# Two chained cross-attention layers with image tokens, pipelined over batch pairs

A Trainium2 kernel in Tile, and a series of changes to it. Each change is traced through the code, then its result is given.

The kernel handles the batches in pairs; each pair has `NU` = 10 units, five per half, and step `g` of one static loop runs a unit of the first layer together with a unit of the second layer that lags by `LAG` = 13 steps. The tensor engine computes scores, transposes and projections into three PSUM pools (`psc` with one four-bank tile, `ptr` and `pms` with two one-bank tiles each), while the scalar, vector and GpSimd engines evacuate, normalise and combine them. `fillers(k, p)` spreads loads, projections and image-token work over the ten steps in four lists, and `held`, `early`, `middle` and `later` defer work to later points or steps. Data dependencies and slot waits follow the order of the code, and `keep_order` adds ordering edges between instructions of the same engine. After the last pair the loop runs on for `LAG + 12` steps, counted by `idle`, to drain the pipeline.

## The inputs

The reference program's inputs, by name, type and shape:

~~~text
x: float32 [64, 256, 320]
ctx_2048: float32 [64, 77, 512]
fside_S_0: float32 [256]
L0_xattn_Wq: float32 [320, 320]
L0_xattn_Wk: float32 [320, 512]
L0_xattn_Wv: float32 [320, 512]
L0_xattn_Wk_ip: float32 [320, 512]
L0_xattn_Wv_ip: float32 [320, 512]
L0_xattn_Wo: float32 [320, 320]
L0_xattn_bo: float32 [320]
L1_xattn_W_q: float32 [320, 320]
L1_xattn_W_k: float32 [512, 320]
L1_xattn_W_v: float32 [512, 320]
L1_xattn_W_k_ip: float32 [512, 320]
L1_xattn_W_v_ip: float32 [512, 320]
L1_xattn_W_out: float32 [320, 320]
L1_xattn_b_out: float32 [320]
~~~

## The kernel

This version passes the check below. Parts that the changes do not touch are left out, as marked.

~~~python
from contextlib import ExitStack
import concourse.bass as bass
import concourse.tile as tile
from concourse import mybir
from concourse.masks import make_identity
from concourse._compat import with_exitstack
F32 = mybir.dt.float32
AF = mybir.ActivationFunctionType
ALU = mybir.AluOpType
AX = mybir.AxisListType
PSUM = bass.MemoryType.PSUM
H = 20
D = 16
C = 320
E = 512
S = 256
T = 77
NIP = 4
TT = T - NIP
P = 128
KE = E // P
PAD = 32
CP = H * PAD
HALF = 64
GV = T + D + 1
M = 64
GR = GV - M
R0, R1 = T - M, TT - M
QR = 32
SLOTS = H + 4
UNITS = (((0, 0), (0, 1), (1, 0), (1, 1), (2, 0)), ((2, 0), (0, 0), (0, 1), (1, 0), (1, 1)))
BU = len(UNITS[0])
PLACES = (16, 0, 24, 8, 32)
HT = H - 4
NU = 2 * BU
LAG = NU + 3
SCALE = D**-0.5
SEM = 0.5
EPS = 1e-12
def keep_order(tc, first):
    before = {}
    kept = {mybir.EngineType.PE, mybir.EngineType.Activation, mybir.EngineType.DVE, mybir.EngineType.Pool}
    for n, ins in enumerate(list(tc.nc.cur_bb.bb.instructions)):
        if ins.engine not in kept and not (ins.engine == mybir.EngineType.SP and n < first):
            continue
        if ins.engine in before:
            tc.add_manual_dep(
# ... lines 48 to 53 left out
def tile_two_cross_attentions(ctx: ExitStack, tc: tile.TileContext, a: dict, out: bass.AP):
    nc = tc.nc
    x_in, c_in, cip_in = a["x"], a["ctx"], a["ctx_ip"]
    NB = x_in.shape[1] // S
    NP = NB // 2
    S2 = 2 * S
    const = ctx.enter_context(tc.tile_pool(name="const", bufs=1))
    big = ctx.enter_context(tc.tile_pool(name="big", bufs=2))
    sp = ctx.enter_context(tc.tile_pool(name="sp", bufs=2))
    small = ctx.enter_context(tc.tile_pool(name="small", bufs=4))
    psc = ctx.enter_context(tc.tile_pool(name="psc", bufs=1, space=PSUM))
    dram = ctx.enter_context(tc.tile_pool(name="dram", bufs=1, space=bass.MemoryType.DRAM))
    ptr = ctx.enter_context(tc.tile_pool(name="ptr", bufs=2, space=PSUM))
    pms = ctx.enter_context(tc.tile_pool(name="pms", bufs=2, space=PSUM))
    def load_chan(name, queue):
        w = const.tile([P, 4, C], F32, tag=name, name=name)
        nc.vector.memset(w[HALF:, 2, :], 0.0)
        nc.vector.memset(w[:HALF, 3, :], 0.0)
        queue.dma_start(w[:, :2, :], a[name][: 2 * P, :].rearrange("(i p) c -> p i c", p=P))
        for b in range(2):
            queue.dma_start(w[b * HALF : (b + 1) * HALF, 2 + b, :], a[name][2 * P :, :])
        return w
    def load_out(name, queue):
        w = const.tile([P, 4, C], F32, tag=name, name=name)
        nc.vector.memset(w[HALF:, 2, :], 0.0)
        nc.vector.memset(w[:HALF, 3, :], 0.0)
        rows = a[name].rearrange("(h d) c -> h d c", d=PAD)[:, :D, :]
        for i in range(2):
            queue.dma_start(w[:, i, :], rows[8 * i : 8 * i + 8])
        for b in range(2):
            queue.dma_start(w[b * HALF : (b + 1) * HALF, 2 + b, :], rows[HT:])
        return w
    def load_ctx_weight(name, queue, into=None):
        w = const.tile([P, KE, C], F32, tag=name, name=name) if into is None else into
        queue.dma_start(w, a[name].rearrange("(k p) c -> p k c", p=P))
        return w
    def load_bias(name, queue):
        w = const.tile([P, 3], F32, tag=name, name=name)
        queue.dma_start(w[:, :2], a[name][: 2 * P, :].rearrange("(i p) o -> p (i o)", p=P))
        for b in range(2):
            queue.dma_start(w[b * HALF : (b + 1) * HALF, 2:], a[name][2 * P :, :])
        return w
    cts, xts = {}, {}
    def load_context(p):
        ct = cts[p] = big.tile([P, KE, 2, T], F32, tag="ct", name=f"ct{p}", bufs=3)
        nc.sync.dma_start(
            ct.rearrange("p k b t -> p k (b t)"),
            c_in[:, 2 * p * T : 2 * (p + 1) * T].rearrange("(k p) t -> p k t", p=P),
        )
    def channels(tag, name, bufs):
        t = big.tile([P, 2 * S2 + S], F32, tag=tag, name=name, bufs=bufs)
        return t[:, : 2 * S2].rearrange("p (i t) -> p i t", i=2), t[:, 2 * S2 :]
    def load_x(p, queue=nc.sync):
        main, last = xts[p] = channels("x", f"x{p}", 4)
        t0 = p * S2
        queue.dma_start(main, x_in[: 2 * P, t0 : t0 + S2].rearrange("(i p) t -> p i t", p=P))
        for b in range(2):
            queue.dma_start(last[b * HALF : (b + 1) * HALF, :], x_in[2 * P :, t0 + b * S : t0 + (b + 1) * S])
    wv, wq, wo, bo = [None] * 2, [None] * 2, [None] * 2, [None] * 2
    cfs = {}
    def load_rows(i):
        r0 = i * P
        n = min(P, NB * T - r0)
        cf = cfs[i] = sp.tile([P, KE, P], F32, tag="cf", name=f"cf{i}")
        nc.sync.dma_start(cf[:, :, :n], c_in[:, r0 : r0 + n].rearrange("(k p) t -> p k t", p=P))
    def key_columns(l, c0, c1):
        return a[f"wk{l}"].rearrange("(k p) c -> p k c", p=P)[:, :, c0:c1]
    wk = [const.tile([P, KE, 2 * P], F32, tag=f"wk{l}", name=f"wk{l}") for l in range(2)]
    wk_last = const.tile([P, KE, P], F32, tag="wk_last", name="wk_last")
# ... lines 123 to 133 left out
    wkip = big.tile([P, KE, C], F32, tag="x", name="wkip", bufs=4)
    wvip = big.tile([P, KE, C], F32, tag="x", name="wvip", bufs=4)
    cip = big.tile([P, 2 * S2 + S], F32, tag="aT1", name="cip", bufs=1)
    cip = cip[:, : KE * NIP * NB].rearrange("p (k t) -> p k t", k=KE)
    smask = const.tile([P, 2], F32, tag="smask", name="smask")
# ... lines 139 to 152 left out
    ident = const.tile([P, P], F32, tag="ident", name="ident")
    make_identity(nc, ident)
    ones = const.tile([P, P], F32, tag="ones", name="ones")
    nc.vector.memset(ones, 1.0)
    def blocks(name, rows, n, width):
        m = const.tile([P, n], F32, tag=name, name=name)
# ... lines 159 to 174 left out
    rest1 = const.tile([P, 4, 2], F32, tag="rest1", name="rest1")
    nc.gpsimd.memset(rest1, 1.0)
    for sign in (1, -1):
        nc.gpsimd.affine_select(
            out=rest1, in_=rest1, pattern=[[-sign * QR, 4], [-sign * R1, 2]], compare_op=ALU.is_ge,
            fill=0.0, base=0 if sign > 0 else R1 - 1, channel_multiplier=sign,
        )
    for n in (2, 1):
        nc.gpsimd.tensor_add(rest1[:, :n], rest1[:, :n], rest1[:, n : 2 * n])
    rest1 = rest1[:, 0]
    gv = [const.tile([P, 3, 4, GV], F32, tag=f"gv{b}", name=f"gv{b}") for b in range(2)]
    gr = [const.tile([P, 3, 2, GR], F32, tag=f"gr{b}", name=f"gr{b}") for b in range(2)]
# ... lines 187 to 192 left out
    v_rest = [const.tile([P, C], F32, tag=f"v_rest{b}", name=f"v_rest{b}") for b in range(2)]
    g_rest = [const.tile([P, R0], F32, tag=f"g_rest{b}", name=f"g_rest{b}") for b in range(2)]
    for t in (*v_rest, *g_rest):
        nc.vector.memset(t, 0.0)
    parts1 = [const.tile([P, 5, 2, M], F32, tag=f"parts1{i}", name=f"parts1{i}") for i in range(3)]
    for t in parts1:
        nc.vector.memset(t[:, 4], 0.0)
    vip_rows = dram.tile([NIP * NB, C], F32, tag="vip_rows", name="vip_rows")
    v_rows = {}
    kipT = const.tile([P, 3, NIP * NB], F32, tag="kipT", name="kipT")
    rip = const.tile([P, NIP * NB], F32, tag="rip", name="rip")
    def image_keys(i):
        ps = pms.tile([P, 512], F32, tag="ms", name=f"kip_ps{i}")
        for k in range(KE):
            for r0, r1 in ((0, P),) if i < 2 else ((0, HALF), (HALF, P)):
                nc.tensor.matmul(
                    ps[r0:r1, : NIP * NB], wkip[:, k, i * P : min((i + 1) * P, C)], cip[:, k, :],
                    start=(k == 0), stop=(k == KE - 1),
                )
        nc.scalar.copy(kipT[:, i, :], ps[:, : NIP * NB])
    def image_rows():
        for r0 in range(0, NIP * NB, P):
            n = min(P, NIP * NB - r0)
            ps = pms.tile([P, 512], F32, tag="ms", name=f"vip_ps{r0}")
            for k in range(KE):
                nc.tensor.matmul(
                    ps[:n, :C], cip[:, k, r0 : r0 + n], wvip[:, k, :], start=(k == 0), stop=(k == KE - 1)
                )
            rows = small.tile([P, C], F32, tag="vm", name=f"vip_rows{r0}", bufs=1)
            nc.scalar.copy(rows[:n], ps[:n, :C])
            nc.sync.dma_start(vip_rows[r0 : r0 + n, :], rows[:n])
    def image_norms():
        sq = wkip.rearrange("p k c -> p (k c)")[:, : KE * NIP * NB].rearrange("p (k t) -> p k t", k=KE)
        nc.vector.tensor_mul(sq, cip, cip)
        ps = pms.tile([P, 512], F32, tag="ms", name="ss_ps")
        for k in range(KE):
            nc.tensor.matmul(ps[:, : NIP * NB], ones, sq[:, k, :], start=(k == 0), stop=(k == KE - 1))
        nc.vector.tensor_scalar_max(rip, ps[:, : NIP * NB], EPS * EPS)
        nc.scalar.activation(rip, rip, AF.Sqrt)
        nc.vector.reciprocal(rip, rip)
    kTs, kbds, qs, vips, aTs = {}, {}, {}, {}, {}
    def keys(l, p, i):
        nt = (T, TT)[l]
        if i == 0:
            kTs[l] = big.tile([P, 2, 2, T], F32, tag=f"kT{l}", name=f"kT{l}_{p}", bufs=1)
        ps = pms.tile([P, 512], F32, tag="ms", name=f"k_ps{l}_{p}_{i}")
        pv = ps[:, : 2 * nt].rearrange("p (b t) -> p b t", b=2)
        for k in range(KE):
            nc.tensor.matmul(
                pv, wk[l][:, k, i * P : (i + 1) * P], cts[p][:, k, :, :nt], start=(k == 0), stop=(k == KE - 1)
            )
        nc.scalar.copy(kTs[l][:, i, :, :nt], pv)
    def last_keys(p):
        ps = pms.tile([P, 512], F32, tag="ms", name=f"kl_ps{p}")
# ... lines 247 to 249 left out
        for l in range(2):
            nt = (T, TT)[l]
            kl = kls[l, p] = big.tile([P, 2, T], F32, tag=f"kl{l}", name=f"kl{l}_{p}", bufs=1 + l)
# ... lines 253 to 256 left out
    def place_image_keys(p):
        k = kipT[:, :, 2 * p * NIP : 2 * (p + 1) * NIP].rearrange("p i (b t) -> p i b t", b=2)
        nc.gpsimd.tensor_copy(kTs[1][:, :, :, TT:], k[:, :2])
        nc.gpsimd.tensor_copy(kls[1, p][:, :, TT:], k[:, 2])
    def keys_by_head(l, p, b):
        kbd = kbds[l, b] = big.tile([P, 3, 2, T], F32, tag=f"kbd{l}", name=f"kbd{l}_{p}_{b}")
        for i, k in ((slice(0, 2), kTs[l][:, :, b, :]), (slice(2, 3), kls[l, p][:, b : b + 1, :])):
            full = [P, k.shape[1], 2, T]
            nc.gpsimd.tensor_tensor(
                kbd[:, i], k.unsqueeze(2).broadcast_to(full),
                head_mask[:, :2].unsqueeze(1).unsqueeze(3).broadcast_to(full), ALU.mult,
            )
    stage = {}
    def value_rows(i, l):
        n = min(P, NB * T - i * P)
        if l == 0:
            stage[i] = sp.tile([P, 2, C], F32, tag="vs", name=f"vs{i}", bufs=1)
        ps = pms.tile([P, 512], F32, tag="ms", name=f"v_ps{l}_{i}")
# ... lines 275 to 277 left out
        if l:
            v_rows[i] = dram.tile([P, 2, C], F32, tag="v_rows", name=f"v_rows{i}", bufs=8)
# ... lines 280 to 282 left out
    def from_rows(to, l, p, b, t0, t1):
        r0 = (2 * p + b) * T
        at, end = r0 + t0, r0 + t1
        while at < end:
            i, r = divmod(at, P)
            n = min(P - r, end - at)
            o = at - r0 - t0
            nc.sync.dma_start(to[o : o + n, :], v_rows[i][r : r + n, l, :])
            at += n
    v0s = {}
    fetched = {}
    def values(l, p, b):
        nt = (T, TT)[l]
        rem = nt - M
        vm = small.tile([P, C], F32, tag="vm", name=f"vm{l}_{p}_{b}", bufs=1)
        vr = v_rest[b] if l else small.tile([8 * rem, C], F32, tag="vr", name=f"vr{p}_{b}", bufs=1)
        for e in range(2):
            from_rows(vm[e * M : (e + 1) * M, :], l, p, b, 0, M)
        for i in range(8):
            r = i // 2 * QR + i % 2 * rem if l else i * rem
            from_rows(vr[r : r + rem, :], l, p, b, M, nt)
        fetched[l] = (vm, vr)
    def place_values(l, p, b):
# ... lines 306 to 336 left out
        v0, vr0 = v0s[b] = (
            small.tile([P, H // 2, 2, D], F32, tag="v0", name=f"v0_{p}_{b}", bufs=2),
            small.tile([8 * rem, SLOTS, D], F32, tag="vr0", name=f"vr0_{p}_{b}", bufs=2),
# ... lines 340 to 356 left out
    def image_values(p, b):
        n, r0 = HT * NIP, (2 * p + b) * NIP
        vip = vips[p, b] = big.tile([n, 2 * P], F32, tag="vip", name=f"vip{p}_{b}", bufs=3)
        for h in range(HT):
            nc.sync.dma_start(vip[h * NIP : (h + 1) * NIP, :], vip_rows[r0 : r0 + NIP, : 2 * P])
    def place_image_values(p, b):
        n, vip = HT * NIP, vips[p, b]
        v = vip.rearrange("p (h d) -> p h d", d=D)
        nc.gpsimd.tensor_tensor(v, v, ip_mask[:n].unsqueeze(2).broadcast_to([n, HT, D]), ALU.mult)
    def last_image_values(p, b):
        r0 = (2 * p + b) * NIP
        v = vips[p, b, "last"] = small.tile([P, NIP, HALF], F32, tag="vlast", name=f"vlast{p}_{b}", bufs=1)
        nc.sync.dma_start(v, vip_rows[r0 : r0 + NIP, 2 * P :].unsqueeze(0).broadcast_to([P, NIP, HALF]))
    grams = {}
    def gram(p, b):
        ct = cts[p]
        ps = pms.tile([P, 512], F32, tag="ms", name=f"g_ps{p}_{b}")
# ... lines 374 to 376 left out
        g = small.tile([P, T], F32, tag="gram", name=f"gram{p}_{b}", bufs=2)
        rows = small.tile([TT, R0], F32, tag="gram_rest", name=f"gram_rest{p}_{b}", bufs=2)
# ... lines 379 to 389 left out
    def place_gram(b):
        g, gx = grams[b], g_rest[b]
        nc.gpsimd.tensor_copy(
            gv[b][:, :, :, :T], g.unsqueeze(1).unsqueeze(1).broadcast_to([P, 3, 4, T])
        )
        full = [P, 3, 2, R0]
        nc.gpsimd.tensor_tensor(
            gr[b][:, :, :, :R0], gx.unsqueeze(1).unsqueeze(1).broadcast_to(full),
            rest1.unsqueeze(1).unsqueeze(3).broadcast_to(full), ALU.mult,
        )
    def halves(name, w, src):
        main, last = src
        ps = [pms.tile([P, 2, S], F32, tag="ms", name=f"{name}_{b}") for b in range(2)]
        for b in range(2):
            for k in range(2):
                for m in range(2):
                    nc.tensor.matmul(
                        ps[b][:, m, :], w[:, k, m * P : (m + 1) * P], main[:, k, b * S : (b + 1) * S],
                        start=(k == 0 and m == 0), stop=False,
                    )
        def rest():
            for m in range(2):
                for b in range(2):
                    rows = slice(b * HALF, (b + 1) * HALF)
                    nc.tensor.matmul(
                        ps[b][:, m, :], w[rows, 2 + b, m * P : (m + 1) * P], last[rows, :],
                        start=False, stop=(m == 1),
                    )
            return ps
        return rest
    held = {}
    def last_queries(l, p):
        main, last = xts[p]
        ps = pms.tile([P, 512], F32, tag="ms", name=f"q_ps{l}_{p}_2")
# ... lines 424 to 431 left out
        def rest():
            for b in range(2):
                for s in range(2):
                    nc.tensor.matmul(
                        to[s][:, b, :], wq[l][:, 2 + b, C - HALF :], last[:, s * P : (s + 1) * P],
                        start=False, stop=(b == 1),
                    )
            q = qs[l, p, 2] = big.tile([P, 2, P], F32, tag=f"q{l}2", name=f"q{l}_{p}_2", bufs=1)
            nc.scalar.copy(q.rearrange("p b t -> p (b t)"), ps[:, :S])
        return rest
    def queries(l, p):
        rest = halves(f"q_ps{l}_{p}", wq[l], xts[p])
        def end():
            ps = rest()
            q = big.tile([P, 2, S2], F32, tag=f"q{l}", name=f"q{l}_{p}", bufs=2 - l)
            for m in range(2):
                qs[l, p, m] = q[:, m, :]
            return [lambda b=b: nc.scalar.copy(q[:, :, b * S : (b + 1) * S], ps[b]) for b in range(2)]
        held["q"] = end
    def project(l, p):
        rest = halves(f"o_ps{l}_{p}", wo[l], aTs[l, p])
        def end():
            ps = rest()
            def out_of(m):
                to = xts[p][0][:, m, :]
                for b in range(2):
                    t = to[:, b * S : (b + 1) * S]
                    nc.vector.scalar_tensor_tensor(t, ps[b][:, m, :], bo[l][:, m : m + 1], t, ALU.add, ALU.add)
                if l:
                    nc.sync.dma_start(out[m * P : (m + 1) * P, p * S2 : (p + 1) * S2], to)
            return [lambda m=m: out_of(m) for m in range(2)]
        held["o"] = end
    def project_last(l, p):
        (main, last), to = aTs[l, p], xts[p][1]
        ps = pms.tile([P, 512], F32, tag="ms", name=f"o_ps{l}_{p}_2")[:, :S]
        c0, t0 = 2 * P, p * S2
        for k in range(3):
            for b in range(2):
                nc.tensor.matmul(
                    ps[b * HALF : (b + 1) * HALF, :], wo[l][:, k + b * (k == 2), c0:],
                    main[:, k, b * S : (b + 1) * S] if k < 2 else last, start=(k == 0), stop=(k == 2),
                )
        nc.vector.scalar_tensor_tensor(to, ps, bo[l][:, 2:], to, ALU.add, ALU.add)
# ... lines 475 to 479 left out
    def eight(t, u):
        return t[:, PLACES[u] : PLACES[u] + 8].rearrange("p (r e) ... -> p r e ...", e=2)
    SEM0 = 4 * T
    def scores(ps, start, stop, l, p, b, u):
        part, s = UNITS[l][u]
        q, kbd, t0 = qs[l, p, part], kbds[l, b], b * S + s * P
        for r in range(4):
            rows = slice(r * QR, (r + 1) * QR)
            nc.tensor.matmul(
                ps[:, r, 2 * T * l : 2 * T * (l + 1)], q[rows, b, :] if part == 2 else q[rows, t0 : t0 + P],
                kbd[rows, part].rearrange("p e t -> p (e t)"), start=start, stop=stop,
            )
    def shifted(ps, l, p, b, u):
        nt = (T, TT)[l]
        name = f"{l}_{p}_{b}{u}"
        if l and u == 0:
            stats[p, b] = (
                small.tile([P, 2 * H, NIP], F32, tag="att", name=f"att{p}_{b}", bufs=3),
                big.tile([P, 2 * H, NIP + D + 1], F32, tag="sums", name=f"sums{p}_{b}", bufs=3),
                small.tile([P, 2 * H], F32, tag="nrm", name=f"nrm{p}_{b}", bufs=3),
            )
        sc = ps[:, :, 2 * T * l : 2 * T * (l + 1)].rearrange("p r (e t) -> p r e t", t=T)
        mx = small.tile([P, 4, 2], F32, tag="mx", name=f"mx{name}")
        nc.vector.tensor_reduce(mx, sc[:, :, :, :nt], AX.X, ALU.max)
        w = ws[l] = sp.tile([P, 4, 2, T], F32, tag=f"w{l}", name=f"w{name}", bufs=2 - l)
# ... lines 505 to 507 left out
    def exponential(l, g, p, b, u):
        w = ws[l]
        if not l:
            nc.scalar.activation(w, w, AF.Exp, scale=SCALE)
            return
        two = ws[l] = parts1[g % 3]
        nc.scalar.activation(two[:, :4].rearrange("p (e a) j t -> p (a j) e t", e=2), w[:, :, :, :M], AF.Exp, scale=SCALE)
        nc.scalar.activation(
            rests(two), w[:, :, :, M:TT], AF.Exp, scale=SCALE
        )
        nc.gpsimd.tensor_copy(eight(stats[p, b][0], u), w[:, :, :, TT:])
    def rests(two):
        r = two[:, 4].rearrange("p j (a c) -> p (j a) c", c=QR)
        return r[:, :, : 2 * R1].rearrange("p r (e t) -> p r e t", e=2)
    def normalize(g):
        w = ws[0]
        sm = small.tile([P, 4, 2], F32, tag="sm", name=f"sm{g}")
        nc.vector.tensor_reduce(sm, w, AX.X, ALU.add)
        nc.vector.reciprocal(sm, sm)
        two = ws[0] = sp.tile([P, 8 * T], F32, tag="parts0", name=f"parts0_{g}")
# ... lines 528 to 533 left out
    def transposed(l, p, b, u, w):
        n = P if l else 8 * R0
        part, s = UNITS[l][u]
        flat = w.rearrange("p i j t -> p (i j t)") if l else w
        ps = ptr.tile([P, 4, P], F32, tag="tr", name=f"tr{l}_{p}_{b}{u}")
        pr = ptr.tile([P, 4, P], F32, tag="tr", name=f"rtr{l}_{p}_{b}{u}")
        for i in range(4):
            nc.tensor.transpose(ps[:, i, :], flat[:, i * P : (i + 1) * P], ident)
        nc.tensor.transpose(pr[:n, 0, :], flat[:, 4 * P : 4 * P + n], ident)
        if l:
            pts[1] = (
                sp.tile([P, 4, P], F32, tag="pt1", name=f"pt1_{p}_{b}_{u}"),
                sp.tile([n, P], F32, tag="pr1", name=f"pr1_{p}_{b}_{u}"),
            )
            nc.scalar.copy(pts[1][0], ps)
            nc.scalar.copy(pts[1][1], pr[:n, 0, :])
            return
        if part == 2:
            pt, rt = pts[0, 2, b] = (
                sp.tile([P, 2, S], F32, tag="pt2", name=f"pt2_{p}_{b}"),
                sp.tile([n, P], F32, tag="pr2", name=f"pr2_{p}_{b}"),
            )
            nc.scalar.copy(
                pt.rearrange("p l (s t) -> p s l t", s=2), ps.rearrange("p (s l) t -> p s l t", s=2)
            )
            nc.scalar.copy(rt, pr[:n, 0, :])
            return
        if s == 0:
            pts[0, part] = (
                sp.tile([P, 4, S], F32, tag="pt0", name=f"pt0_{p}_{b}_{part}"),
                sp.tile([n, S], F32, tag="pr0", name=f"pr0_{p}_{b}_{part}"),
            )
        pt, rt = pts[0, part]
        nc.scalar.copy(pt[:, :, s * P : (s + 1) * P], ps)
        nc.scalar.copy(rt[:, s * P : (s + 1) * P], pr[:n, 0, :])
    def keep_busy(n, pool=ptr, tag="tr"):
        if n:
            ps = pool.tile([P, 4, P], F32, tag=tag, name=f"busy{len(busy)}")
            busy.append(n)
            for i in range(n):
                nc.tensor.transpose(ps[:, i % 4, :], ident, ident)
    busy = []
    def semantics(ps, start, stop, p, b, u, rows):
        part, _ = UNITS[1][u]
        pt, rt = rows
        for i in range(4):
            for j in range(2):
                half_rows = slice(j * M, (j + 1) * M)
                at = SEM0 + i // 2 * GV
                nc.tensor.matmul(
                    ps[:, i % 2 * 2 + j, at : at + GV], pt[half_rows, i, :], gv[b][half_rows, part, i, :],
                    start=start and i < 2, stop=False,
                )
        for r in range(4):
# ... lines 588 to 592 left out
    def by_block(ps):
        return ps[:, :, SEM0 : SEM0 + 2 * GV].rearrange("p r (e t) -> p r e t", t=GV)
    def weighted(ps, p, b, u, w):
        sm = by_block(ps)
        prod = sp.tile([P, 4, 2, TT], F32, tag="prod", name=f"prod{p}_{b}{u}", bufs=1)
        nc.vector.tensor_tensor(
            prod[:, :, :, :M], sm[:, :, :, :M], w[:, :4].rearrange("p (e a) j t -> p (a j) e t", e=2), ALU.mult
        )
        nc.vector.tensor_tensor(prod[:, :, :, M:], sm[:, :, :, M:TT], rests(w), ALU.mult)
        return prod
    def attend(p, b, part):
        if (0, p) not in aTs:
            aTs[0, p] = channels("aT0", f"aT0_{p}", 1)
        main, last = aTs[0, p]
        pool, tag = (pms, "ms") if b or part else (ptr, "tr")
        ps = pool.tile([P, 2, S], F32, tag=tag, name=f"pv{p}_{b}_{part}")
        both = b == 1 and part == 1
        def heads(to, b, pair, pt, start):
            nc.tensor.matmul(
                to, v0s[b][0][:, pair].rearrange("p e d -> p (e d)"), pt, start=start, stop=False
            )
        def rest(to, b, slot, rt, stop):
            nc.tensor.matmul(
                to, v0s[b][1][:, slot : slot + 2].rearrange("p e d -> p (e d)"), rt, start=False, stop=stop
            )
        rows = [slice(j * PAD, (j + 1) * PAD) for j in range(4)]
        pt, rt = pts[0, part]
        for j in range(4):
            heads(ps[rows[j], 0, :], b, 4 * part + j, pt[:, j, :], True)
        for j in range(4):
            rest(ps[rows[j], 0, :], b, 2 * (4 * part + j), rt, not both)
        if both:
            for j in range(4):
                heads(ps[rows[j], 1, :], j // 2, 8 + j % 2, pts[0, 2, j // 2][0][:, j % 2, :], False)
            for s in range(2):
                for j in range(4):
                    rest(
                        ps[rows[j], 1, s * P : (s + 1) * P], j // 2, HT + 4 * s + 2 * (j % 2),
                        pts[0, 2, j // 2][1], s == 1,
                    )
        nc.scalar.copy(main[:, part, b * S : (b + 1) * S], ps[:, 0, :])
        if both:
            nc.scalar.copy(last, ps[:, 1, :])
    lasts = {}
    def text_output(p, b):
        sums = stats[p, b][1]
        rec = small.tile([P, 2 * H], F32, tag="rec", name=f"rec{p}_{b}", bufs=2)
        nc.vector.reciprocal(rec, sums[:, :, NIP + D])
        an = big.tile([P, 2, HT, D], F32, tag="an", name=f"an{p}_{b}", bufs=1)
        if b == 0:
            lasts[p] = big.tile([P, 2, 2, H - HT, D], F32, tag="an_last", name=f"an_last{p}", bufs=1)
        by_head(an, lasts[p][:, :, b], sums[:, :, NIP : NIP + D], rec)
        return an
    def text_transposed(p, b):
        an = made["an"]
        if b == 0:
            aTs[1, p] = channels("aT1", f"aT1_{p}", 1)
        main = aTs[1, p][0]
        for s in range(2):
            ps = ptr.tile([P, 4, P], F32, tag="tr", name=f"atr{p}_{b}{s}")
            t = an[:, s].rearrange("p h d -> p (h d)")
            for i in range(2):
                nc.tensor.transpose(ps[:, i, :], t[:, i * P : (i + 1) * P], ident)
            t0 = b * S + s * P
            nc.scalar.copy(main[:, :, t0 : t0 + P], ps[:, :2])
    def last_image_outputs(p, b):
        v = vips[p, b, "last"].rearrange("p t (h d) -> p t h d", d=D)
        w, to = weights[p, b, "last"], lasts[p][:, :, b]
        part = [P, 2, H - HT, D]
        for t in range(NIP):
            prod = small.tile(part, F32, tag="ip_last", name=f"ip_last{p}_{b}{t}", bufs=1)
            nc.gpsimd.tensor_tensor(
                prod, v[:, t].unsqueeze(1).broadcast_to(part), w[:, :, :, t].unsqueeze(3).broadcast_to(part), ALU.mult
            )
            nc.gpsimd.tensor_add(to, to, prod)
    def last_transposed(p):
        ps = pms.tile([P, 512], F32, tag="ms", name=f"ltr{p}")
        for s in range(2):
            nc.tensor.transpose(
                ps[:, s * P : (s + 1) * P], lasts[p][:, s].rearrange("p b h d -> p (b h d)"), ident
            )
        nc.scalar.copy(aTs[1, p][1], ps[:, :S])
    one = const.tile([P, 1], F32, tag="one", name="one")
    def by_head(to, last, t, factor):
        n = t.shape[2]
        for out, at in ((to[:, 0], 0), (last, HT), (to[:, 1], H + 4)):
            m = H - HT if out is last else HT
            full = [P, 2, m, n] if out is last else [P, m, n]
            k = 2 * m if out is last else m
            x, f = t[:, at : at + k], factor[:, at : at + k]
            if out is last:
                x = x.rearrange("p (s h) d -> p s h d", s=2)
                f = f.rearrange("p (s h) -> p s h", s=2)
            nc.gpsimd.tensor_tensor(out, x, f.unsqueeze(len(full) - 1).broadcast_to(full), ALU.mult)
    nums = {}
    full = [P, 2 * H, NIP]
    least = {}
    def image_least(p, b):
        total = stats[p, b][1][:, :, NIP + D]
        t = least[p, b] = small.tile([P, 2 * H], F32, tag="least", name=f"least{p}_{b}", bufs=1)
        nc.gpsimd.tensor_mul(t, total, total)
    def image_squares(p, b):
        r = stats[p, b][2]
        nc.vector.scalar_tensor_tensor(r, least[p, b], EPS * EPS, r, ALU.mult, ALU.max)
    def image_norm(p, b):
        r = stats[p, b][2]
        nc.scalar.activation(r, r, AF.Sqrt, scale=(SCALE / SEM) ** 2)
        nc.scalar.activation(one, r[:, :1], AF.Exp, scale=0.0)
    def image_scores(p, b):
        att, sums, r = stats[p, b]
        num = nums[p, b] = small.tile(full, F32, tag="num", name=f"num{p}_{b}", bufs=2)
        nc.vector.reciprocal(r, r)
        nc.gpsimd.tensor_mul(num, sums[:, :, :NIP], r.unsqueeze(2).broadcast_to(full))
        nc.gpsimd.tensor_add(num, num, att)
    def image_shifted(p, b):
        num = nums[p, b]
        most = small.tile([P, 2 * H], F32, tag="most", name=f"most{p}_{b}", bufs=1)
        nc.vector.tensor_reduce(most, num, AX.X, ALU.max)
        nc.gpsimd.tensor_sub(num, num, most.unsqueeze(2).broadcast_to(full))
    def image_exponential(p, b):
        nc.scalar.activation(nums[p, b], nums[p, b], AF.Exp, scale=SCALE)
    def image_weights(p, b):
        num = nums[p, b]
        m = small.tile([P, 2, H], F32, tag="imx", name=f"imx{p}_{b}", bufs=1)
        r = m.rearrange("p s h -> p (s h)")
        nc.vector.tensor_reduce(r, num, AX.X, ALU.add)
        nc.vector.reciprocal(r, r)
        nc.gpsimd.tensor_mul(m, m, smask.unsqueeze(2).broadcast_to([P, 2, H]))
        to = weights[p, b] = small.tile([P, 2, HT, NIP], F32, tag="iw", name=f"iw{p}_{b}", bufs=2)
        last = weights[p, b, "last"] = small.tile(
            [P, 2, H - HT, NIP], F32, tag="iw_last", name=f"iw_last{p}_{b}", bufs=1
        )
        by_head(to, last, num, r)
    weights = {}
    def image_transposed(p):
        n = HT * NIP
        ps = ptr.tile([P, 4, P], F32, tag="tr", name=f"itr{p}")
        for b in range(2):
            w = weights[p, b].rearrange("p s h t -> p s (h t)")
            for s in range(2):
                nc.tensor.transpose(ps[:n, 2 * b + s, :], w[:, s], ident)
        wT = big.tile([n, S2], F32, tag="iwT", name=f"iwT{p}", bufs=1)
        nc.scalar.copy(wT, ps[:n].rearrange("p j t -> p (j t)"))
        return wT
    def image_attend(p):
        wT = made["wT"]
        both = [pms.tile([P, 512], F32, tag="ms", name=f"ipv{p}_{i}") for i in range(2)]
        for b in range(2):
            for i in range(2):
                rows = slice(i * QR, (i + 1) * QR)
                nc.tensor.matmul(
                    both[i][:, b * S : (b + 1) * S], vips[p, b][rows, i * P : (i + 1) * P],
                    wT[rows, b * S : (b + 1) * S], start=True, stop=True,
                )
        def out_of(i):
            main = aTs[1, p][0]
            if p == NP - 1:
                nc.vector.tensor_add(main[:, i, :], both[i], main[:, i, :])
                return
            nc.scalar.copy(t[:, i, :], both[i])
            if i:
                nc.gpsimd.tensor_add(main, t, main)
        t = big.tile([P, 2, S2], F32, tag="ip_out", name=f"ip_out{p}", bufs=1)
        return [lambda i=i: out_of(i) for i in range(2)]
    made = {}
    def fillers(k, p):
        f = ([], [], [], [])
        def add(half, q, fn, *args):
            if 0 <= q < NP:
                f[half].append((fn, args))
        if k == 0:
            if p == 0:
                for l in range(2):
                    add(0, p, value_rows, 0, l)
                add(1, p, values, 0, p, 0)
            add(0, p - 1, gram, p - 1, 0)
            add(0, p - 3, project_last, 1, p - 3)
            add(2, p - 2, text_transposed, p - 2, 0)
            if p:
                add(2, p, place_values, 0, p, 0)
            add(2, p - 1, values, 1, p - 1, 0)
        elif k == 1:
            if p == 0:
                for l in range(2):
                    add(l, p, value_rows, 1, l)
                add(1, p, place_values, 0, p, 0)
            add(0, p - 1, project, 0, p - 1)
            add(1, p - 2, last_image_values, p - 2, 0)
            add(1, p - 1, place_gram, 0)
            add(1, p, keys_by_head, 0, p, 1)
            add(1, p - 1, keys_by_head, 1, p - 1, 0)
        elif k == 2:
            if p == 0:
                for i in range(2):
                    add(0, p, keys, 1, p, i)
            add(0, p - 1, project_last, 0, p - 1)
            add(1, p + 1, load_x, p + 1)
            add(1, p - 1, lambda: made.update(q=last_queries(1, p - 1)))
            add(2, p - 1, lambda: made["q"]())
            add(1, p - 1, place_values, 1, p - 1, 0)
            add(1, p, values, 0, p, 1)
        elif k == 3:
            add(0, p + 1, load_context, p + 1)
            add(0, p, lambda: last_queries(0, p)())
            if p == 0:
                add(1, p, image_keys, 0)
            add(1, p - 1, queries, 1, p - 1)
            add(1, p, place_values, 0, p, 1)
            add(1, p - 1, keys_by_head, 1, p - 1, 1)
        elif k == 4:
            if p == 0:
                add(0, p, image_keys, 1)
            else:
                add(0, p, keys, 1, p, 0)
            add(1, p - 1, values, 1, p - 1, 1)
            add(1, p - 2, last_image_outputs, p - 2, 0)
            add(1, p + 1, queries, 0, p + 1)
        elif k == 5:
            if p == 0:
                add(0, p, image_keys, 2)
            add(0, p + 1, keys, 0, p + 1, 0)
            add(1, p - 1, gram, p - 1, 1)
            add(2, p - 2, text_transposed, p - 2, 1)
            add(1, p - 2, last_image_values, p - 2, 1)
        elif k == 6:
            while len(made_rows) * P < min(NB, 2 * (p + 2)) * T:
                rows_todo.extend((len(made_rows), l) for l in range(2))
                made_rows.append(rows_todo[-1])
            for n in range(len(rows_todo) // 2):
                add(0, p, value_rows, *rows_todo.pop(0))
            if p == 0:
                add(0, p, image_norms)
            else:
                add(1, p, keys, 1, p, 1)
            add(1, p, place_image_keys, p)
        elif k == 7:
            add(0, p + 1, keys, 0, p + 1, 1)
            add(1, p + 1, last_keys, p + 1)
            add(1, p - 2, lambda: made.update(wT=image_transposed(p - 2)))
            add(1, p - 2, last_image_outputs, p - 2, 1)
            add(1, p - 1, image_values, p - 1, 0)
            if p == 0:
                add(1, p, image_rows)
        elif k == 8:
            while rows_todo:
                add(0, p, value_rows, *rows_todo.pop(0))
            add(1, p - 1, place_gram, 1)
            add(1, p + 1, keys_by_head, 0, p + 1, 0)
            add(1, p - 1, image_values, p - 1, 1)
            add(1, p - 1, place_values, 1, p - 1, 1)
            add(1, p - 2, last_transposed, p - 2)
            add(3, p - 2, lambda: held.update(i=lambda: image_attend(p - 2)))
        else:
            add(0, p - 2, project, 1, p - 2)
            add(1, p + 1, values, 0, p + 1, 0)
            for b in range(2):
                add(1, p - 1, place_image_values, p - 1, b)
        return f
    rows_todo, made_rows = [], [0, 1]
    def unit(g):
        return (g // NU, g % NU // BU, g % BU) if 0 <= g < NP * NU else None
    for i in range(2):
        keys(0, 0, i)
    last_keys(0)
    keys_by_head(0, 0, 0)
    queries(0, 0)
    for fn in held.pop("q")():
        fn()
    def sums_out(ps):
        nc.scalar.copy(eight(stats[before1[:2]][1], before1[2]), by_block(ps)[:, :, :, TT:])
        if ends:
            image_least(*before1[:2])
    last0 = last1 = before1 = None
    later, early, middle = {}, {}, {}
    for g in range(NP * NU + LAG + 12):
        p, k = divmod(g, NU)
        first, second, third, begin = fillers(k, p)
        if g == NU + 3:
            in_order = len(nc.cur_bb.bb.instructions)
        load_more(g)
        now = [unit(g), unit(g - LAG)]
        ps = prod = None
        for fn, args in early.pop(g, ()):
            fn(*args)
        drains = [fn for what in ("q", "o") if what in held for fn in held.pop(what)()]
        for fn in drains:
            fn()
        drains = []
        if now[0] or now[1] or before1:
            ps = psc.tile([P, 4, 512], F32, tag="sc", name=f"sc{g}")
            todo = []
            if before1:
                todo.append((semantics, (*before1[:3], before1[4])))
            for l in range(2):
                if now[l]:
                    todo.append((scores, (l, *now[l])))
            for n, (fn, args) in enumerate(todo):
                fn(ps, n == 0, n == len(todo) - 1, *args)
        for fn, args in begin:
            fn(*args)
        if "i" in held:
            drains += held.pop("i")()
        for fn in drains:
            fn()
        ends = before1 and before1[2] == BU - 1
        for l in range(2):
            if now[l]:
                shifted(ps, l, *now[l])
        if g in middle:
            fn, args = middle.pop(g)
            fn(*args)
        new1 = None
        if last1:
            transposed(1, *last1)
            new1 = (*last1, pts[1])
        if now[0] and k != 5:
            exponential(0, g, *now[0])
        if k == 2:
            for fn, args in first:
                fn(*args)
        if before1:
            prod = weighted(ps, *before1[:4])
        if g - NP * NU in (18, 19):
            keep_busy(6)
        if k != 2:
            for fn, args in first:
                fn(*args)
        if before1 and k in (1, 6, 8):
            sums_out(ps)
        if last0:
            transposed(0, *last0)
        idle = g - NP * NU
        if idle > 2:
            keep_busy(14 if now[1] else {13: 12, 14: 16, 15: 14, 16: 16, 17: 16}.get(idle, 0))
        if idle == 17:
            fn, args = second.pop(0)
            fn(*args)
            keep_busy(8)
        if now[0] and k == 5:
            exponential(0, g, *now[0])
        if before1 and k not in (1, 6, 8):
            sums_out(ps)
        if now[1]:
            exponential(1, g, *now[1])
        if now[0]:
            normalize(g)
        for fn, args in later.pop(g, ()):
            fn(*args)
        if before1:
            q, b, u = before1[:3]
            nc.vector.tensor_reduce(eight(stats[q, b][2], u), prod, AX.X, ALU.add)
            if ends:
                image_squares(q, b)
                made["an"] = text_output(q, b)
                later[g + 1] = [(image_scores, (q, b))]
                middle[g + 2] = (image_shifted, (q, b))
                later[g + 2] = [(image_exponential, (q, b))]
                early[g + 3] = [(image_weights, (q, b))]
        for fn, args in second:
            fn(*args)
        if last0:
            q, b, u, _ = last0
            if u == 1 or u == BU - 1:
                attend(q, b, int(u > 1))
        for fn, args in third:
            fn(*args)
        if g in (6, 7, 9, 10, 18, 19) or -6 <= idle <= -2:
            keep_busy(8, pms, "ms")
        if ends:
            image_norm(*before1[:2])
        last0 = (*now[0], ws[0]) if now[0] else None
        before1 = new1
        last1 = (*now[1], ws[1]) if now[1] else None
    keep_order(tc, in_order)
def kernel(**inputs):
    import numpy as np
    import concourse.bacc as bacc
    from concourse.bass_utils import run_bass_kernel_spmd
    given = {k: np.asarray(v) for k, v in inputs.items()}
    nb = given["x"].shape[0]
    ctx_rows = given["ctx_2048"].reshape(nb * T, E)
    ip_rows = given["ctx_2048"][:, TT:, :].reshape(nb * NIP, E)
    def padded(w):
        rows = np.zeros((H, PAD, C), w.dtype)
        rows[:, :D] = w.reshape(H, D, C)
        return rows.reshape(CP, C)
    laid = {
        "x": given["x"].reshape(nb * S, C).T,
        "ctx": ctx_rows.T,
        "ctx_ip": ip_rows.T,
        "smask": given["fside_S_0"].reshape(S // P, P).T,
        "wq0": given["L0_xattn_Wq"].T,
        "wk0": given["L0_xattn_Wk"].T,
        "wv0": given["L0_xattn_Wv"].T,
        "wo0": padded(given["L0_xattn_Wo"].T),
        "bo0": given["L0_xattn_bo"].reshape(C, 1),
        "wq1": given["L1_xattn_W_q"],
        "wk1": given["L1_xattn_W_k"],
        "wv1": given["L1_xattn_W_v"],
        "wkip1": given["L1_xattn_W_k_ip"],
# ... lines 993 to 998 left out
    for name, v in laid.items():
        v = np.ascontiguousarray(v)
        arrays[f"in_{name}_dram"] = v
        aps[name] = nc.dram_tensor(
            f"in_{name}_dram", v.shape, mybir.dt.from_np(v.dtype), kind="ExternalInput"
        ).ap()
    out = nc.dram_tensor("out_0_dram", (C, nb * S), F32, kind="ExternalOutput").ap()
# ... lines 1006 to 1011 left out
~~~

## The check

Each version is built for the chip and then run in the instruction-level simulator with its race detector on. The run must end, and the outputs must be finite and agree with the reference within bounds. A version can fail by a data race (a PSUM bank conflict among them), a semaphore race, a deadlock, NaN or inf, wrong values, a read of memory that it has not written, or a refusal by the build. The simulator fills memory that was never written with NaN and refuses most reads of bytes that still belong to an earlier tile. Tile gives a tile its slot at its first write; tiles of one tag take their slots in the order in which the code first writes them, while other ready work may be reordered; a deadlock over slots is found when the kernel is built.

## Change 1, to the kernel above

~~~diff
--- before.py
+++ after.py
@@ -907,17 +907,13 @@
             new1 = (*last1, pts[1])
         if now[0] and k != 5:
             exponential(0, g, *now[0])
-        if k == 2:
-            for fn, args in first:
-                fn(*args)
         if before1:
             prod = weighted(ps, *before1[:4])
         if g - NP * NU in (18, 19):
             keep_busy(6)
-        if k != 2:
-            for fn, args in first:
-                fn(*args)
-        if before1 and k in (1, 6, 8):
+        for fn, args in first:
+            fn(*args)
+        if before1 and k in (1, 8):
             sums_out(ps)
         if last0:
             transposed(0, *last0)
@@ -930,7 +926,7 @@
             keep_busy(8)
         if now[0] and k == 5:
             exponential(0, g, *now[0])
-        if before1 and k not in (1, 6, 8):
+        if before1 and k not in (1, 8):
             sums_out(ps)
         if now[1]:
             exponential(1, g, *now[1])
~~~

The change runs the `first` fillers after `weighted` at every `k`, and moves `sums_out` at `k == 6` behind `transposed(0, ...)`. Two things are to be checked: whether `project_last` at `k == 2` still updates `xts[p - 1][1]` before `last_queries` reads it, and whether `sums_out` at `k == 6` still reads `ps` before the next `sc` tile takes the slot.

At `k == 2` the `first` list holds `project_last(0, p - 1)`, or the two `keys` calls when `p == 0`. It now runs behind `weighted`, which reads `ps` and `w` and writes `prod`, and still ahead of `for fn, args in second`. `project_last` updates `to`, which is `xts[p][1]`, with `nc.vector.scalar_tensor_tensor`. `last_queries` is called in `second`, and its `rest`, which reads `last`, in `third`. The update precedes the read in the code, so the tracked dependency holds the matmul back.

`psc` has `bufs=1`, so step `g + 1` writes its `sc` tile only when step `g`'s readers are done. At `k == 6` `sums_out(ps)` moves behind `transposed(0, *last0)` but stays in the same iteration. That function uses `tr` tiles and copies them out itself, so nothing ahead of `sums_out` needs the next `sc` tile and no circle forms.

The tests `k in (1, 8)` and `k not in (1, 8)` give one call per `before1`. At `k == 6` that is half 0, unit 1; `image_least` reads the slots at `k == 9`.

Verdict: it passes the check.

Result: the version passed the check.

## Change 2, on top of change 1

~~~diff
--- before.py
+++ after.py
@@ -907,6 +907,9 @@
             new1 = (*last1, pts[1])
         if now[0] and k != 5:
             exponential(0, g, *now[0])
+        if k == 2:
+            for fn, args in first:
+                fn(*args)
         if before1:
             prod = weighted(ps, *before1[:4])
         if g - NP * NU in (18, 19):
~~~

The change adds a loop over `first` ahead of `weighted` at `k == 2`, beside the unconditional loop after it. Two things are to be checked: whether each filler in `first` at `k == 2`, `project_last` among them, runs exactly once per step, and whether the `ms` tiles written ahead of `weighted` are evacuated without waiting on later work in the kept engine order.

The loop `for fn, args in first:` iterates a list without emptying it. At `k == 2` the new loop runs it ahead of `weighted`, and the unconditional loop runs the same list again behind it. At `p == 0` that repeats `keys(1, 0, i)`, which refills a new `kT1` tile with the same numbers.

From `p` 1 on it repeats `project_last(0, p - 1)`. Its last printed step is `nc.vector.scalar_tensor_tensor(to, ps, bo[l][:, 2:], to, ALU.add, ALU.add)` with `to` = `xts[p][1]`, an update in place. Two calls leave `to + 2 * (ps + bo)`. Channels 256 to 319 of every pair thus carry the first layer's projection and bias twice. They feed the second layer's queries and remain as the residual, so the output values are wrong.

For the `ms` tiles, the two from `project` are evacuated by `drains` at the start of the step. Each `project_last` call takes one tile and reads it out with its own vector instruction, and `keys` uses its own scalar copy. None of these waits on later work, so the slots turn over correctly.

Verdict: it gives wrong values.

Result: the version gave wrong values.

~~~text
output 0 (64, 256, 320): relative error 1.986e-01 (under 2e-2 is asked for); farthest at (60, 112, 262): 6.177433967590332 for 3.295577049255371
~~~

## Change 3, on top of change 1

~~~diff
--- before.py
+++ after.py
@@ -926,7 +926,7 @@
             keep_busy(8)
         if now[0] and k == 5:
             exponential(0, g, *now[0])
-        if before1 and k not in (1, 8):
+        if before1 and k not in (1, 6, 8):
             sums_out(ps)
         if now[1]:
             exponential(1, g, *now[1])
~~~

The change adds 6 to the values of `k` at which the later call of `sums_out` is skipped. Two things are to be checked: whether the two conditions together call `sums_out` exactly once for every `before1`, whatever `k` is, and whether every slot of `stats[p, b][1]` is written before `image_least`, `text_output` and `image_scores` read it.

The version it starts from calls `sums_out` early when `k in (1, 8)`; the later call now requires `k not in (1, 6, 8)`. At `k` 1 and 8 the early call runs, at seven other values the later one, and at `k == 6` neither condition is true. There `before1` is `unit(g - 15)`: at `g` 16 it is pair 0, half 0, unit 1.

`sums_out` copies `by_block(ps)[:, :, :, TT:]`, 21 columns, into `eight(stats[p, b][1], u)`, which starts at `PLACES[u]`. `PLACES[1]` is 0, so slots 0 to 7 of the 40 in pair 0's `sums` tile for half 0 get no write. The other four units fill slots 8 to 39.

At `g` 19 unit 4 sets `ends`, and `sums_out` calls `image_least`. Its `total` is `stats[p, b][1][:, :, NIP + D]` over all 40 slots, so `nc.gpsimd.tensor_mul(t, total, total)` reads eight unwritten ones. The reciprocal in `text_output` reads the same column later in that step. A chip would use leftover bytes there.

Verdict: it reads memory that it has not written, or goes out of bounds.

Result: the version read memory that it had not written, or went out of bounds.

~~~text
RuntimeError: Attempt to read data for sbuf tensor sums0_0_1029 (id: 161) accessed memory that's partially uninitialized
~~~
